# Rework of the cross-partition LayerNorm sum exchange through DRAM: layout of the scratch tensor, the put and got transfers, and their waits

A Trainium2 kernel in raw Bass, reviewed for correctness before it was run.

## The reference

~~~python
import numpy as np
import jax
import jax.numpy as jnp
def _softmax(x, axis=-1):
    return jax.nn.softmax(x, axis=axis)
def _gelu(x):
    return jax.nn.gelu(x, approximate=True)
def _silu(x):
    return jax.nn.silu(x)
def _sigmoid(x):
    return jax.nn.sigmoid(x)
def _layernorm(x, axis=-1, eps=1e-05):
    m = jnp.mean(x, axis=axis, keepdims=True)
    v = jnp.var(x, axis=axis, keepdims=True)
    return (x - m) / jnp.sqrt(v + eps)
def _scatter_add(tgt, idx, src, axis=0):
    return tgt.at[idx].add(src)
def _segment_sum(src, seg, n):
    return jax.ops.segment_sum(src, seg, n)
kernel_name = 'mk_sandwich_d1_jaxref_r8_631e5f'
def setup_inputs(seed: int=0):
    np.random.seed(seed)
    _w = jnp.asarray
    def _L0_attn_setup():
        import jax, jax.numpy as jnp
        import numpy as np
        B, N, E, HD = (4, 256, 256, 128)
        E2 = 2 * E
        EPS = 1e-06
        key = jax.random.key(seed)
        ks = jax.random.split(key, 7)
        s = 0.02
        return {'x': jax.random.normal(ks[0], (B, N, E), dtype=jnp.float32), 'Wq1': jax.random.normal(ks[1], (E, HD), dtype=jnp.float32) * s, 'Wq2': jax.random.normal(ks[2], (HD, E2), dtype=jnp.float32) * s, 'Wk1': jax.random.normal(ks[3], (E, HD), dtype=jnp.float32) * s, 'Wk2': jax.random.normal(ks[4], (HD, E2), dtype=jnp.float32) * s, 'Wv': jax.random.normal(ks[5], (E, E2), dtype=jnp.float32) * s, 'Wo': jax.random.normal(ks[6], (E2, E), dtype=jnp.float32) * s, 'norm_w': jnp.ones((E2,), dtype=jnp.float32)}
    _L0_attn_in = _L0_attn_setup()
    def _L0_ffn_setup():
        import jax, jax.numpy as jnp
        import numpy as np
        N_BLOCKS = 6
        DIM = 256
        HIDDEN = 4 * DIM
        LN_EPS = 1e-05
        W_SCALE = 0.02
        def _block(x, w1, b1, w2, b2):
            h = jax.nn.gelu(jnp.einsum('bsd,hd->bsh', x, w1) + b1, approximate=False)
            return jnp.einsum('bsh,dh->bsd', h, w2) + b2 + x
        def _layernorm(x, g, b):
            mu = jnp.mean(x, axis=-1, keepdims=True)
            var = jnp.mean(jnp.square(x - mu), axis=-1, keepdims=True)
            return (x - mu) * jax.lax.rsqrt(var + LN_EPS) * g + b
        key = jax.random.key(seed)
        ks = jax.random.split(key, 4)
        x = jax.random.normal(ks[0], (4, 256, DIM), dtype=jnp.float32)
        W1 = jax.random.normal(ks[1], (N_BLOCKS, HIDDEN, DIM), dtype=jnp.float32) * W_SCALE
        B1 = jnp.zeros((N_BLOCKS, HIDDEN), dtype=jnp.float32)
        W2 = jax.random.normal(ks[2], (N_BLOCKS, DIM, HIDDEN), dtype=jnp.float32) * W_SCALE
        B2 = jnp.zeros((N_BLOCKS, DIM), dtype=jnp.float32)
        LN_G = jnp.ones((N_BLOCKS - 1, DIM), dtype=jnp.float32)
        LN_B = jnp.zeros((N_BLOCKS - 1, DIM), dtype=jnp.float32)
        return {'x': x, 'W1': W1, 'B1': B1, 'W2': W2, 'B2': B2, 'LN_G': LN_G, 'LN_B': LN_B}
    _L0_ffn_in = _L0_ffn_setup()
    _d = {'L0_attn_x': _L0_attn_in['x'], 'L0_attn_Wq1': _L0_attn_in['Wq1'], 'L0_attn_Wq2': _L0_attn_in['Wq2'], 'L0_attn_Wk1': _L0_attn_in['Wk1'], 'L0_attn_Wk2': _L0_attn_in['Wk2'], 'L0_attn_Wv': _L0_attn_in['Wv'], 'L0_attn_Wo': _L0_attn_in['Wo'], 'L0_attn_norm_w': _L0_attn_in['norm_w'], 'L0_ffn_W1': _L0_ffn_in['W1'], 'L0_ffn_B1': _L0_ffn_in['B1'], 'L0_ffn_W2': _L0_ffn_in['W2'], 'L0_ffn_B2': _L0_ffn_in['B2'], 'L0_ffn_LN_G': _L0_ffn_in['LN_G'], 'L0_ffn_LN_B': _L0_ffn_in['LN_B']}
    _x0 = _d['L0_attn_x']
    _d['L0_attn_x'] = jax.random.normal(jax.random.fold_in(jax.random.key(seed), 1), (4, 512, 256), dtype=_x0.dtype)
    del _x0
    return _d
def reference(L0_attn_x, L0_attn_Wq1, L0_attn_Wq2, L0_attn_Wk1, L0_attn_Wk2, L0_attn_Wv, L0_attn_Wo, L0_attn_norm_w, L0_ffn_W1, L0_ffn_B1, L0_ffn_W2, L0_ffn_B2, L0_ffn_LN_G, L0_ffn_LN_B):
    def _L0_attn_ref(x, Wq1, Wq2, Wk1, Wk2, Wv, Wo, norm_w):
        import jax, jax.numpy as jnp
        import numpy as np
        B, N, E, HD = (4, 256, 256, 128)
        E2 = 2 * E
        EPS = 1e-06
        q = jax.nn.silu(x @ Wq1 @ Wq2)
        log_f_raw = x @ Wk1 @ Wk2
        v = x @ Wv
        f = jax.nn.sigmoid(log_f_raw)
        log_f = jax.nn.log_sigmoid(f)
        a = jnp.exp(log_f)
        k = 1.0 - a
        def combine(c1, c2):
            a1, b1 = c1
            a2, b2 = c2
            return (a1 * a2, a2 * b1 + b2)
        _, h = jax.lax.associative_scan(combine, (a, k * v), axis=1)
        out = q * h
        out = out * jax.lax.rsqrt(jnp.mean(out * out, axis=-1, keepdims=True) + EPS)
        out = out * norm_w
        return out @ Wo
    def _L0_ffn_ref(x, W1, B1, W2, B2, LN_G, LN_B):
        import jax, jax.numpy as jnp
        import numpy as np
        N_BLOCKS = 6
        DIM = 256
        HIDDEN = 4 * DIM
        LN_EPS = 1e-05
        W_SCALE = 0.02
        def _block(x, w1, b1, w2, b2):
            h = jax.nn.gelu(jnp.einsum('bsd,hd->bsh', x, w1) + b1, approximate=False)
            return jnp.einsum('bsh,dh->bsd', h, w2) + b2 + x
        def _layernorm(x, g, b):
            mu = jnp.mean(x, axis=-1, keepdims=True)
            var = jnp.mean(jnp.square(x - mu), axis=-1, keepdims=True)
            return (x - mu) * jax.lax.rsqrt(var + LN_EPS) * g + b
        for i in range(N_BLOCKS):
            x = _block(x, W1[i], B1[i], W2[i], B2[i])
            if i < N_BLOCKS - 1:
                x = _layernorm(x, LN_G[i], LN_B[i])
        return x
    x = L0_attn_x
    x = x + _layernorm(_L0_attn_ref(_layernorm(x, axis=-1), L0_attn_Wq1, L0_attn_Wq2, L0_attn_Wk1, L0_attn_Wk2, L0_attn_Wv, L0_attn_Wo, L0_attn_norm_w), axis=-1)
    x = x + _layernorm(_L0_ffn_ref(_layernorm(x, axis=-1), L0_ffn_W1, L0_ffn_B1, L0_ffn_W2, L0_ffn_B2, L0_ffn_LN_G, L0_ffn_LN_B), axis=-1)
    return x
_drawn_inputs = setup_inputs
def setup_inputs(seed=0):
    import zlib
    import numpy as np
    out = dict(_drawn_inputs(seed))
    spreads = {'L0_attn_norm_w': (1.0, 0.2),
     'L0_ffn_B1': (0.0, 0.1),
     'L0_ffn_B2': (0.0, 0.1),
     'L0_ffn_LN_G': (1.0, 0.2),
     'L0_ffn_LN_B': (0.0, 0.1)}
    factors = {'L0_attn_Wk1': 6.352, 'L0_attn_Wk2': 6.374}
    for name, (base, spread) in spreads.items():
        noise = np.random.default_rng([zlib.crc32(name.encode()), seed]).standard_normal(out[name].shape)
        drawn = base * np.exp(spread * noise) if base else spread * noise
        out[name] = jnp.asarray(drawn.astype(out[name].dtype))
    for name, factor in factors.items():
        out[name] = (out[name] * factor).astype(out[name].dtype)
    return out
~~~

## The kernel before

This version passed the check below.

Parts that the change does not touch are left out, as marked.

~~~python
import numpy as np
import concourse.bass as bass
from concourse import mybir
from contextlib import ExitStack
NT = 4
NB = 6
SPIN = 13
TAIL = 3
TOK = 512
LAG = 3
RING = 4
HR = 4
EPS_LN = 1e-5
EPS_RMS = 1e-6
L1_SLOT = (0, 1, 2, 1)
L3_SLOT = (3, 0, 3, 2)
F_SLOT = (1, 0, 3, 2)
MS_COUNT = (1, 2, 6, 10)
WHEN_HI = {(0, 2): 5, (0, 7): 6, (1, 6): 7, (2, 0): 8}
STEADY = (3, 1, 2, 0)
AW = {"q1": 0, "k1": 256, "q2": 512, "k2": 1024, "v": 1536, "o": 2560}
SIGNALS = """ldx00 ldx01 ldx02 ldx03 ldx1 ldx2 ldx3 ldw_q1 ldw_k1 ldw_q2 ldw_k2 ldw_v ldw_o ldid ldsmall
ldp0 ldp1 put1 got1 put2 got2 away0 away1 away2_0 away2_1 away3 tokens0 tokens1
tokens20 tokens21 tokens22 tokens23 tokens_last stored one consts idle_in nw sel w1_hi wq2_hi wk2_hi wv_hi wo_hi wq1_lo
wk1_lo wq2_lo wk2_lo wv_lo wo_lo wo_scaled bias wp_hi wp_lo f_st f_mv f_ve f_rs f_nm f_ng f_ct f_sc l1_st l1_mv l1_ve l1_ng l1_rs
l1_nb l1_nm l2_st l2_mv l2_ve l2_ng l2_rs l2_nb l2_nm x1 l3_st l3_mv l3_ve l3_ng l3_rs l3_nb l3_nm turn1 turn3
xhi1 xlo1 xhi3 xn xlo3 xhi xlo u uhi ulo zq tq q zk t1 t2 a v kv scan o ohi osq olo proj ssum sq_turn sq_part
rms ms mm1 ghi gf hlo mm2 y sum1 tr1 red1 tot1 mub ctr sqr sum2 tr2 red2 tot2 vae rsd rsb nn res swap swap_last pre
end z_st z_mv z_ve z_rs z_nm z_vs z_nb z_af z_ng z_ct fin0 fin1""".split()
class Awaiting:
    def __init__(self, engine):
        self.engine = engine
        self.passed = {}
    def wait_ge(self, semaphore, value):
        if self.passed.get(semaphore.name, 0) < value:
            self.passed[semaphore.name] = value
            self.engine.wait_ge(semaphore, value)
def both(ap):
    return ap.rearrange("p (k m) -> p k m", k=2)
def by_chunk(ap):
    return ap.rearrange("p (c m) -> p c m", c=4)
def by_block(ap):
    return ap.rearrange("p (b f) -> p b f", f=32)
def sandwich(nc, x, wq1, wk1, wq2, wk2, wv, wo, small, w1, w2, ident_in, out):
    f32 = mybir.dt.float32
    f32r = mybir.dt.float32r
    ALU = mybir.AluOpType
    ACT = mybir.ActivationFunctionType
    AX = mybir.AxisListType.X
    with ExitStack() as ctx:
        def sb(name, shape, dt=f32):
            return ctx.enter_context(nc.sbuf_tensor(name, shape, dt))
        X = sb("X", [128, NT, 4, 256])
        R = sb("R", [128, NT, 4, 256])
        XH = sb("XH", [128, 4, 2, TOK], f32r)
        XL = sb("XL", [128, 4, 2, TOK], f32r)
        WH = sb("WH", [128, 2, 4096], f32r)
        WL = sb("WL", [128, 2, 4096], f32r)
        STG = sb("STG", [128, 2, 1024])
        HH = sb("HH", [128, HR, TOK], f32r)
        HL = sb("HL", [128, HR, TOK], f32r)
        SM = sb("SM", [128, 84])
        NW, B1, BS, LG, LB = SM[:, 0:4], SM[:, 4:52], SM[:, 52:64], SM[:, 64:74], SM[:, 74:84]
        SA = sb("SA", [128, TOK])
        TB = sb("TB", [128, TOK])
        MB = sb("MB", [128, 2, TOK])
        P1 = sb("P1", [128, 2, 16])
        P2 = sb("P2", [128, 2, 16])
        G1 = sb("G1", [128, 2, 4, 16])
        G2 = sb("G2", [128, 2, 4, 16])
        MU = sb("MU", [128, 16])
        VS = sb("VS", [128, 16])
        VN = sb("VN", [128, 16])
        RN = sb("RN", [128, 16])
        FB = sb("FB", [128, TOK])
        AB = sb("AB", [128, 2, TOK])
        KB = sb("KB", [128, 2, TOK])
        QB = sb("QB", [128, 4, TOK])
        SB = sb("SB", [128, 4, TOK])
        UH = sb("UH", [128, 2, TOK], f32r)
        UL = sb("UL", [128, 2, TOK], f32r)
        OH = sb("OH", [128, 2, TOK], f32r)
        OL = sb("OL", [128, 2, TOK], f32r)
        ID = sb("ID", [128, 128])
        ONE = sb("ONE", [128, 1])
        WARM = sb("WARM", [128, 1])
        QU = sb("QU", [128, 1])
        MH = sb("MH", [128, 16])
        ST = sb("ST", [128, NT, 4, 6])
        MV = sb("MV", [128, NT, 4, 2])
        VE = sb("VE", [128, NT, 4])
        RS = sb("RS", [128, NT, 4])
        MS = sb("MS", [128, NT, 4])
        PR = sb("PR", [128, 16])
        SEL = sb("SEL", [128, 128])
        NM = sb("NM", [128, NT, 4])
        NBS = sb("NBS", [128, NT, 4])
        HALF = sb("HALF", [128, 1])
        IDLE = sb("IDLE", [128, 1], f32r)
        BK = [ctx.enter_context(nc.psum_tensor(f"BK{i}", [128, TOK], f32)) for i in range(8)]
        PA = [BK[6], BK[7]]
        ACC = [[BK[4], BK[5]], [BK[6], BK[7]]]
        END = [BK[4], BK[5], BK[2], BK[3]]
        TURNS = nc.dram_tensor("turns", (4, TOK, 256), f32, kind="Internal").ap()
        SUMS = nc.dram_tensor("sums", (4 * NB, 2, 128, 16), f32, kind="Internal").ap()
        S = {name: ctx.enter_context(nc.semaphore("s_" + name)) for name in SIGNALS}
        bank = {}
        raw = {"q1": R[:, 3, 0, :], "k1": R[:, 3, 1, :],
               "q2": R[:, 3, 2:4, :].rearrange("p a n -> p (a n)"),
               "k2": R[:, 2, 0:2, :].rearrange("p a n -> p (a n)"),
               "v": R[:, 1, :, :].rearrange("p a n -> p (a n)"),
               "o": STG[:, 0, :]}
        size = {"q1": 256, "k1": 256, "q2": 512, "k2": 512, "v": 1024, "o": 1024}
        def feat(t, k):
            return R[:, t, :, k * 128:(k + 1) * 128]
        def proj_bank(c):
            return PA[c // 2][:, (c % 2) * 256:(c % 2) * 256 + 256]
        def w_att(name, a, n):
            a += AW[name]
            return WH[:, 1, a:a + n], WL[:, 1, a:a + n]
        def w_ffn(b, a, n):
            return WH[:, b % 2, a:a + n], WL[:, b % 2, a:a + n]
        def acc_of(n):
            return ACC[0] if n < 2 else ACC[(n + 1) % 2]
        block = ctx.enter_context(nc.Block())
        @block.tensor
        def _(eng):
            pe = Awaiting(eng)
            freed = [None] * 8
            def claim(b):
                if freed[b]:
                    pe.wait_ge(*freed[b])
            def mm3(dst, pairs):
                todo = []
                for (sh, sl), (mh, ml) in pairs:
                    todo += [(sl, mh), (sh, ml), (sh, mh)]
                for i, (s, m) in enumerate(todo):
                    r = eng.matmul(dst, s, m, start=i == 0, stop=i == len(todo) - 1)
                return r
            def spin():
                pe.wait_ge(S["idle_in"], 1)
                for i in range(SPIN):
                    eng.matmul(PA[1][:, :], IDLE[:, :].to_broadcast([128, 128]), IDLE[:, :].to_broadcast([128, TOK]), start=True,
                               stop=True)
            def first_turn0(b):
                claim(b)
                pe.wait_ge(S["ldid"], 16)
                for c in range(2):
                    pe.wait_ge(S["f_sc"] if c else S["f_nm"], 1)
                    for k in range(2):
                        o = 256 * k + 128 * c
                        m = eng.transpose(BK[b][:, o:o + 128], R[:, 0, c, k * 128:(k + 1) * 128], ID[:, :])
                m.then_inc(S["turn1"], 1)
                bank["turn1", 0, 0] = BK[b]
                freed[b] = S["xlo1"], 1
            def first_turn1(b0, b1):
                claim(b0)
                claim(b1)
                pe.wait_ge(S["ldid"], 16)
                bank["turn1", 0, 1] = [BK[b0][:, 0:256], BK[b1][:, 0:256]]
                for c in (2, 3):
                    pe.wait_ge(S["f_nm"], c)
                    o = 128 * (c - 2)
                    for k in range(2):
                        m = eng.transpose(bank["turn1", 0, 1][k][:, o:o + 128], R[:, 0, c, k * 128:(k + 1) * 128], ID[:, :])
                        if c == 3:
                            m.then_inc(S["turn1"], 1)
                freed[b0] = S["xlo1"], 2
                freed[b1] = S["xlo1"], 3
            def first_hh(q, h, b):
                claim(b)
                pe.wait_ge(S["w1_hi"], 1)
                for k in range(2):
                    pe.wait_ge(S["xhi1"], 2 * h + k + 1)
                    eng.matmul(BK[b][:, 0:256], w_att(("q1", "k1")[q], 128 * k, 128)[0],
                               XH[:, L1_SLOT[0], k, 256 * h:256 * h + 256], start=(k == 0), stop=False)
                bank["u", 0, q, h] = BK[b]
                freed[b] = S["ulo"], 2 * h + q + 1
            def first_lh(q, h):
                pe.wait_ge(S["wq1_lo"] if q == 0 else S["wk1_lo"], 1)
                for k in range(2):
                    eng.matmul(bank["u", 0, q, h][:, 0:256], w_att(("q1", "k1")[q], 128 * k, 128)[1],
# ... lines 183 to 313 left out
            def last_mm2(j, chunks=range(4)):
                n = 4 * NB - 1
                blk, hs = NB - 1, (8 * n + j) % HR
                pe.wait_ge(S["hlo"], 8 * n + j + 1)
                pe.wait_ge(S["ghi"], 8 * n + j + 1)
# ... lines 319 to 351 left out
            mm2(3, 1); mm2(3, 2); mm2(3, 3); mm2(3, 4); mm1(3, 6, 2); mm1(3, 7, 0)
            for g in range(8 * 4, 8 * (4 * NB - 1)):
                mm1(g // 8, g % 8, STEADY[g % 4])
                mm2((g - LAG) // 8, (g - LAG) % 8)
            n = 4 * NB - 1
            for j in range(3):
                mm1(n, j, (3, 1, 0)[j])
# ... lines 359 to 372 left out
        def _(eng):
# ... lines 374 to 376 left out
            def sel():
                ve.wait_ge(S["ldid"], 16)
                eng.tensor_reduce(SEL[:, :].rearrange("p (h i) -> p h i", h=4),
                                  ID[:, :].rearrange("p (g i) -> p i g", g=4).unsqueeze(1).to_broadcast([128, 4, 32, 4]),
                                  AX, ALU.add).then_inc(S["sel"], 1)
            def f_st(c):
# ... lines 383 to 433 left out
                ve.wait_ge(S["xn"], 2 * t + k + 1)
                eng.tensor_tensor(XL[:, L3_SLOT[t], k, :], bank["turn3", t, k][:, :],
                                  XH[:, L3_SLOT[t], k, :].bitcast(f32), ALU.subtract).then_inc(S["xlo3"], 1)
            def ulo(t, q):
                ve.wait_ge(S["uhi"], 2 * t + q + 3)
                ve.wait_ge(S["zq"] if q == 0 else S["zk"], 4 * t)
                eng.tensor_tensor(UL[:, q, :], bank["u", t, q][:, :], UH[:, q, :].bitcast(f32),
                                  ALU.subtract).then_inc(S["ulo"], 1)
            def q(t, m):
                ve.wait_ge(S["tq"], 4 * t + m + 1)
                eng.scalar_tensor_tensor(QB[:, m, :], QB[:, m, :], 1.0, bank["zq", t, m][:, :],
                                         ALU.add, ALU.mult).then_inc(S["q"], 1)
            def kv(t, m):
                p, vb = m % 2, bank["v", t, m]
                ve.wait_ge(S["v"], 4 * t + m + 1)
                if t < 2:
                    ve.wait_ge(S["a"], 4 * t + m + 1)
                else:
                    ve.wait_ge(S["t2"], 4 * (t - 2) + m + 1)
                eng.scalar_tensor_tensor(vb[:, :], (AB if t < 2 else KB)[:, p, :], -1.0, vb[:, :],
                                         ALU.add, ALU.mult).then_inc(S["kv"], 1)
            def scan(t, m):
                vb = bank["v", t, m]
                ve.wait_ge(S["kv"], 4 * t + m + 1)
                ve.wait_ge(S["a"], 4 * t + m + 1)
                eng.tensor_tensor_scan(vb[:, :], AB[:, m % 2, :], vb[:, :], 0.0, ALU.mult, ALU.add).then_inc(S["scan"], 1)
            def o(t, m):
                ve.wait_ge(S["scan"], 4 * t + m + 1)
                ve.wait_ge(S["q"], 4 * t + m + 1)
                eng.tensor_tensor(QB[:, m, :], QB[:, m, :], bank["v", t, m][:, :], ALU.mult).then_inc(S["o"], 1)
            def olo(t, m):
                p, i = m % 2, 4 * t + m
                ve.wait_ge(S["ohi"], i + 1)
                if i >= 2:
                    ve.wait_ge(S["proj"], i - 1)
                eng.tensor_tensor(OL[:, p, :], QB[:, m, :], OH[:, p, :].bitcast(f32), ALU.subtract).then_inc(S["olo"], 1)
            def to_ms(t):
                return EPS_LN / 512, (4 if t < 2 else 16) * EPS_RMS * EPS_LN, ALU.mult, ALU.add
            def ms(t, h=None):
                ve.wait_ge(S["rms"], t + 1)
                if h is None:
                    eng.tensor_scalar(MS[:, t, :], bank["rms", t][:, 0:4], *to_ms(t)).then_inc(S["ms"], 1)
                    return
                rows = slice(32 * h, 32 * h + 32)
                eng.tensor_scalar(MS[rows, t, :], bank["rms", t][rows, 0:16].rearrange("p (c h) -> p h c", h=4)[:, h, :],
                                  *to_ms(t)).then_inc(S["ms"], 1)
            def sq_turn(t):
                ve.wait_ge(S["ssum"], 3 * t + 3)
                eng.transpose(SB[:, 1, :], SB[:, 0, :]).then_inc(S["sq_turn"], 1)
            def sq_part(t):
                ve.wait_ge(S["sq_turn"], t - 1)
                if t > 2:
                    ve.wait_ge(S["rms"], t)
                eng.tensor_reduce(PR[:, :], by_block(SB[:, 1, :]), AX, ALU.add).then_inc(S["sq_part"], 1)
            def hlo(n, j):
                g = 8 * n + j
                ve.wait_ge(S["gf"], g + 1)
                if g >= HR:
                    ve.wait_ge(S["mm2"], g - HR + 1)
                eng.tensor_tensor(HL[:, g % HR, :], bank["mm1", n, j][:, :], HH[:, g % HR, :].bitcast(f32),
                                  ALU.subtract).then_inc(S["hlo"], 1)
            def y(n, k):
                b, t = n // 4, n % 4
                ve.wait_ge(S["mm2"], 8 * n + 8)
                ve.wait_ge(S["ldsmall"], 16)
                ve.wait_ge(S["bias"], 1)
                eng.scalar_tensor_tensor(feat(t, k), by_chunk(acc_of(n)[k][:, :]), BS[:, 2 * b + k:2 * b + k + 1],
                                         feat(t, k), ALU.add, ALU.add).then_inc(S["y"], 1)
            def tr1(n):
                ve.wait_ge(S["sum1"], n + 1)
                if n:
                    ve.wait_ge(S["red2"], n)
                eng.transpose(TB[:, :], SA[:, :]).then_inc(S["tr1"], 1)
            def red1(n):
                ve.wait_ge(S["tr1"], n + 1)
                eng.tensor_reduce(P1[:, n % 2, :], by_block(TB[:, :]), AX, ALU.add).then_inc(S["red1"], 1)
            def tot1(n):
                ve.wait_ge(S["got1"], 64 * n + 64)
                if n:
                    ve.wait_ge(S["mub"], n)
                eng.tensor_reduce(MU[:, :], G1[:, n % 2].rearrange("p g b -> p b g"), AX, ALU.add).then_inc(S["tot1"], 1)
            def mub(n):
                ve.wait_ge(S["tot1"], n + 1)
                if n:
                    ve.wait_ge(S["ctr"], 2 * n)
                eng.transpose(by_block(MB[:, 0, :]),
                              MU[:, :].unsqueeze(2).to_broadcast([128, 16, 32])).then_inc(S["mub"], 1)
            def ctr(n, k):
                t = n % 4
                ve.wait_ge(S["mub"], n + 1)
                ve.wait_ge(S["y"], 2 * n + k + 1)
                eng.scalar_tensor_tensor(feat(t, k), by_chunk(MB[:, 0, :]), -1.0 / 256, feat(t, k),
                                         ALU.mult, ALU.add).then_inc(S["ctr"], 1)
            def tr2(n):
                ve.wait_ge(S["sum2"], n + 1)
                eng.transpose(TB[:, :], SA[:, :]).then_inc(S["tr2"], 1)
            def red2(n):
                ve.wait_ge(S["tr2"], n + 1)
                eng.tensor_reduce(P2[:, n % 2, :], by_block(TB[:, :]), AX, ALU.add).then_inc(S["red2"], 1)
            def tot2(n):
                ve.wait_ge(S["got2"], 64 * n + 64)
                if n:
                    ve.wait_ge(S["vae"], n)
                eng.tensor_reduce(VS[:, :], G2[:, n % 2].rearrange("p g b -> p b g"), AX, ALU.add).then_inc(S["tot2"], 1)
            def vae(n):
                ve.wait_ge(S["tot2"], n + 1)
                if n:
                    ve.wait_ge(S["rsd"], n)
                eng.tensor_scalar(VN[:, :], VS[:, :], 1.0 / 256, EPS_LN, ALU.mult, ALU.add).then_inc(S["vae"], 1)
            def rsb(n):
                ve.wait_ge(S["rsd"], n + 1)
                if n:
                    ve.wait_ge(S["nn"], 2 * n)
                eng.transpose(by_block(MB[:, 1, :]),
                              RN[:, :].unsqueeze(2).to_broadcast([128, 16, 32])).then_inc(S["rsb"], 1)
            def nn(n, k):
                b, t = n // 4, n % 4
                ve.wait_ge(S["rsb"], n + 1)
                ve.wait_ge(S["ldsmall"], 16)
                ve.wait_ge(S["sqr"], 2 * n + k + 1)
                eng.scalar_tensor_tensor(feat(t, k), feat(t, k), LG[:, 2 * b + k:2 * b + k + 1], by_chunk(MB[:, 1, :]),
                                         ALU.mult, ALU.mult).then_inc(S["nn"], 1)
            def xlo(n, k):
                b, t = n // 4, n % 4
                ve.wait_ge(S["xhi"], 2 * n + k + 1)
                eng.scalar_tensor_tensor(by_chunk(XL[:, F_SLOT[t], k, :]), feat(t, k), LB[:, 2 * b + k:2 * b + k + 1],
                                         by_chunk(XH[:, F_SLOT[t], k, :].bitcast(f32)),
                                         ALU.add, ALU.subtract).then_inc(S["xlo"], 1)
            def swap(t, k):
                ve.wait_ge(S["y"], 2 * (4 * NB - 4 + t) + k + 1)
                ve.wait_ge(S["red2"], 4 * NB - 4)
                if t == 1:
                    ve.wait_ge(S["away0"], 128)
                elif t == 2:
                    ve.wait_ge(S["away1"], 128)
                eng.transpose(by_chunk((SA, TB)[k][:, :]), feat(t, k)).then_inc(S["swap"], 1)
            def swap_last(k):
                t = NT - 1
                ve.wait_ge(S["res"], k + 1)
                ve.wait_ge(S["o"], 16)
                eng.transpose(by_chunk(QB[:, k, :]), feat(t, k)).then_inc(S["swap_last"], 1)
            def z_st(n, c):
                t = n % 4
                if t == NT - 1:
                    ve.wait_ge(S["end"], c + 1)
                    src = END[c][:, 0:256]
                else:
                    ve.wait_ge(S[f"tokens2{c}"] if t == 2 else S[f"tokens{t}"], 16)
                    src = R[:, t, c, :]
                eng.bn_stats(ST[:, t, c, :], src).then_inc(S["z_st"], 1)
            def z_mv(n, c):
                t = n % 4
                ve.wait_ge(S["z_st"], 4 * t + c + 1)
                eng.bn_aggr(MV[:, t, c, :], ST[:, t, c, :]).then_inc(S["z_mv"], 1)
            def z_vs(c):
                t = NT - 1
                ve.wait_ge(S["z_mv"], 4 * t + c + 1)
                eng.tensor_scalar(VE[:, t, c:c + 1], MV[:, t, c, 1:2], EPS_LN, 1.0,
                                  ALU.add, ALU.mult).then_inc(S["z_vs"], 1)
            def z_nb(c):
                ve.wait_ge(S["z_rs"], 4 * 2 + c + 1)
                eng.scalar_tensor_tensor(NBS[:, 2, c:c + 1], MV[:, 2, c, 0:1], -1.0, RS[:, 2, c:c + 1],
                                         ALU.mult, ALU.mult).then_inc(S["z_nb"], 1)
            def z_nm(n, c):
                t = n % 4
                ve.wait_ge(S["z_rs"], 4 * t + c + 1)
                eng.tensor_scalar(R[:, t, c, :], R[:, t, c, :], MV[:, t, c, 0:1], RS[:, t, c:c + 1],
                                  ALU.subtract, ALU.mult).then_inc(S["z_nm"], 1)
            def fin0(t, c):
                if t < 2:
                    ve.wait_ge(S["z_nm"], 4 * t + c + 1)
                    r = eng.tensor_tensor(R[:, t, c, :], R[:, t, c, :], X[:, t, c, :], ALU.add)
                else:
                    ve.wait_ge(S["z_ct"], c + 1 if t == 2 else c + 3)
                    ve.wait_ge(S["z_rs"], 4 * t + c + 1)
                    if t == NT - 1:
                        ve.wait_ge(S["pre"], 4)
                    src = R[:, t, c, :] if t == 2 else END[c][:, 0:256]
# ... lines 612 to 649 left out
            hlo(5, 6); rsb(3); tot1(4); hlo(5, 7); nn(3, 0); nn(3, 1); xlo(3, 0); xlo(3, 1)
            for n in range(6, 4 * NB - 3):
                hlo(n, 0)
                mub(n - 2)
# ... lines 654 to 690 left out
        def _(eng):
# ... lines 692 to 871 left out
            def res(k):
                ac.wait_ge(S["xlo"], 2 * (4 * NB - 5) + k + 1)
                ac.wait_ge(S["bias"], 1)
                ac.wait_ge(S["ldsmall"], 16)
                eng.activation(feat(NT - 1, k), feat(NT - 1, k), ACT.Identity,
                               bias=BS[:, 2 * NB - 2 + k:2 * NB - 1 + k]).then_inc(S["res"], 1)
            def pre(c):
                ac.wait_ge(S["tokens_last"], 16)
                ac.wait_ge(S["y"], 2 * (4 * NB - 2))
                if c == 2:
                    ac.wait_ge(S["hlo"], 8 * (4 * NB - 2) + 7)
                elif c == 3:
                    ac.wait_ge(S["hlo"], 8 * (4 * NB - 1) + 1)
                eng.activation(END[c][:, 0:256], R[:, NT - 1, c, :], ACT.Copy).then_inc(S["pre"], 1)
            def away2_1(g):
# ... lines 887 to 937 left out
            ghi(4, 5); ghi(4, 6); gf(4, 5); ghi(4, 7); gf(4, 6); gf(4, 7); wp_hi(10)
            for n in range(5, 4 * NB - 2):
                xhi(n - 3, 0)
                xhi(n - 3, 1)
                for j in range(8):
# ... lines 943 to 947 left out
                    piece = WHEN_HI.get((n % 4, j))
                    if piece is not None and n < 4 * NB - 4:
                        wp_hi(4 * (n // 4) + piece)
            xhi(19, 0); ghi(22, 0); res(0); gf(22, 0); ghi(22, 1); ghi(22, 2); gf(22, 1); xhi(19, 1); gf(22, 2)
# ... lines 952 to 958 left out
        def _(eng):
# ... lines 960 to 1003 left out
            def wo_scaled():
                po.wait_ge(S["ldw_o"], 16)
                po.wait_ge(S["nw"], 1)
                wide = STG[:, 0, :].rearrange("p (m n) -> p m n", m=4)
                eng.tensor_tensor(wide, wide, NW[:, :].unsqueeze(2).to_broadcast([128, 4, 256]),
                                  ALU.mult).then_inc(S["wo_scaled"], 1)
            def bias():
# ... lines 1011 to 1082 left out
                eng.tensor_tensor(SA[:, :], SA[:, :], TB[:, :], ALU.add).then_inc(S["sum2"], 1)
            def rsd(n):
                po.wait_ge(S["vae"], n + 1)
                if n:
                    po.wait_ge(S["rsb"], n)
                eng.tensor_tensor(RN[:, :], VN[:, :], MH[:, :], ALU.pow).then_inc(S["rsd"], 1)
            def z_ve(n, c):
                t = n % 4
                po.wait_ge(S["z_mv"], 4 * t + c + 1)
                plus_eps(VE[:, t, c:c + 1], MV[:, t, c, 1:2]).then_inc(S["z_ve"], 1)
            def z_rs(n, c):
                t = n % 4
                if t < NT - 1:
                    po.wait_ge(S["z_ve"], 4 * t + c + 1)
                else:
                    po.wait_ge(S["z_vs"], c + 1)
                eng.tensor_tensor(RS[:, t, c:c + 1], VE[:, t, c:c + 1], MH[:, 0:1], ALU.pow).then_inc(S["z_rs"], 1)
            def fin1(t, c):
                if t == 2:
                    po.wait_ge(S["z_af"], c - 1)
                else:
                    po.wait_ge(S["z_nm"], 4 * t + c + 1)
                eng.tensor_tensor(R[:, t, c, :], R[:, t, c, :], X[:, t, c, :], ALU.add).then_inc(S["fin1"], 1)
            idle_in(); mhalf(); half(); quarter(); f_rs(0); f_rs(1); wk1_lo(); wq1_lo(); wq2_lo(); wk2_lo(); wv_lo()
            nw_minus(); wo_scaled(); l1_ve(1); l1_rs(1); l1_ng(1); l1_nb(1); wo_lo(); wp_lo(1, 0); wp_lo(1, 1)
            ssum(0, 1); ssum(0, 2); l1_ve(2); l1_ng(2); bias(); l1_rs(2); l1_nb(2); ssum(0, 3); wp_lo(2, 0)
            wp_lo(2, 1); l2_ve(0); l2_ng(0); l2_rs(0); l2_nb(0); x1(0, 0); x1(0, 1); x1(0, 2); wp_lo(3, 0); x1(0, 3)
            ssum(1, 1); wp_lo(3, 1); l3_ng(0); l3_ve(0); l3_rs(0); l3_nb(0); wp_lo(4, 0); ssum(1, 2); ssum(1, 3)
            wp_lo(4, 1); l1_ve(3); l2_ng(1); l2_ve(1); l2_rs(1); l2_nb(1); l1_rs(3); x1(1, 0); l1_ng(3); x1(1, 1)
            l1_nb(3); x1(1, 2); x1(1, 3); l3_ve(1); l3_rs(1); l3_ng(1); l3_nb(1); ssum(2, 1); ssum(2, 2); ssum(2, 3)
            l2_ng(2); l2_ve(2); l2_rs(2); l2_nb(2); sum1(0); x1(2, 0); x1(2, 1); x1(2, 2); ssum(3, 1); x1(2, 3)
            l3_ng(2); l3_ve(2); l3_rs(2); l3_nb(2); ssum(3, 2); ssum(3, 3); sum2(0); l2_ve(3); l2_ng(3); l2_rs(3)
            l2_nb(3); x1(3, 0); x1(3, 1); x1(3, 2); x1(3, 3); l3_ve(3); l3_rs(3); l3_ng(3); l3_nb(3); wp_lo(5, 0)
            sum1(1); wp_lo(5, 1); wp_lo(6, 0); wp_lo(6, 1); rsd(0); wp_lo(7, 0); wp_lo(7, 1); wp_lo(8, 0); sum2(1)
            wp_lo(8, 1)
            for n in range(2, 4 * NB - 4):
                p = 4 * (n // 4)
                sum1(n)
                rsd(n - 1)
                if n % 4 == 3 and n < 4 * NB - 8:
                    wp_lo(p + 10, 0)
                    wp_lo(p + 10, 1)
                if n % 4 == 0:
                    wp_lo(p + 7, 0)
                    wp_lo(p + 7, 1)
                sum2(n)
                if n % 4 == 0:
                    wp_lo(p + 8, 0)
                    wp_lo(p + 8, 1)
                if n % 4 == 2 and n < 4 * NB - 8:
                    wp_lo(p + 9, 0)
                    wp_lo(p + 9, 1)
            rsd(19); z_ve(20, 0); z_ve(20, 1); z_rs(20, 0); z_ve(20, 2); z_rs(20, 1); z_ve(20, 3); z_rs(20, 2)
            fin1(0, 1); z_ve(21, 0); z_rs(20, 3); z_rs(21, 0); z_ve(21, 1); z_rs(21, 1); fin1(0, 3); z_ve(21, 2)
            z_rs(21, 2); z_ve(21, 3); z_rs(21, 3); fin1(1, 1); z_ve(22, 0); z_rs(22, 0); z_ve(22, 1); z_ve(22, 2)
            z_rs(22, 1); z_ve(22, 3); fin1(1, 3); z_rs(22, 2); z_rs(22, 3); fin1(2, 2); z_rs(23, 0); fin1(2, 3)
            z_rs(23, 1); z_rs(23, 2); z_rs(23, 3)
        @block.sync
        def _(eng):
            sp = Awaiting(eng)
            srcs = {"q1": wq1, "k1": wk1, "q2": wq2, "k2": wk2, "v": wv, "o": wo}
            def ldx0(c):
                eng.dma_start(X[:, 0, c, :], x[0][:, c, :]).then_inc(S[f"ldx0{c}"], 16)
            def ldx(t):
                eng.dma_start(X[:, t, :, :], x[t]).then_inc(S[f"ldx{t}"], 16)
            def ldw(w):
                eng.dma_start(raw[w], srcs[w]).then_inc(S["ldw_" + w], 16)
            def ldp(p):
                b, i = (p - 1) // 4, (p - 1) % 4
                if p == 2:
                    sp.wait_ge(S["wo_lo"], 1)
                elif p > 2:
                    sp.wait_ge(S["wp_lo"], 2 * (p - 2))
                src = (w1 if i < 2 else w2)[b][:, (i % 2) * 1024:(i % 2) * 1024 + 1024]
                eng.dma_start(STG[:, p % 2, :], src).then_inc(S["ldp1"] if p % 2 else S["ldp0"], 16)
            def put1(n):
                sp.wait_ge(S["red1"], n + 1)
                eng.dma_start(SUMS[n, 0], P1[:, n % 2, :]).then_inc(S["put1"], 16)
            def got1(n):
                sp.wait_ge(S["put1"], 16 * n + 16)
                if n:
                    sp.wait_ge(S["tot1"], n)
                for h in range(4):
                    eng.dma_start(G1[32 * h:32 * h + 32, n % 2],
                                  SUMS[n, 0].rearrange("(g q) b -> q g b", g=4)).then_inc(S["got1"], 16)
            def put2(n):
                sp.wait_ge(S["red2"], n + 1)
                eng.dma_start(SUMS[n, 1], P2[:, n % 2, :]).then_inc(S["put2"], 16)
            def got2(n):
                sp.wait_ge(S["put2"], 16 * n + 16)
                if n:
                    sp.wait_ge(S["tot2"], n)
                for h in range(4):
                    eng.dma_start(G2[32 * h:32 * h + 32, n % 2],
                                  SUMS[n, 1].rearrange("(g q) b -> q g b", g=4)).then_inc(S["got2"], 16)
            def away(place, k):
                rows = TURNS[place].rearrange("(b j) f -> j b f", j=32)
                if place == 3:
                    sp.wait_ge(S["swap_last"], k + 1)
                    tmp, gone = QB[:, k, :], S["away3"]
                else:
                    sp.wait_ge(S["swap"], 2 * place + k + 1)
                    tmp, gone = (SA, TB)[k], (S["away0"], S["away1"], S["away2_0"])[place]
                for g in range(4):
                    a = 128 * k + 32 * g
                    eng.dma_start(rows[:, :, a:a + 32],
                                  tmp[32 * g:32 * g + 32].rearrange("j (b i) -> j b i", i=32)).then_inc(gone, 16)
            def tokens(place, t):
                sp.wait_ge((S["away0"], S["away1"], None, S["away3"])[place], 128)
                eng.dma_start(R[:, t, :, :], TURNS[place].rearrange("(c p) f -> p c f", c=4)).then_inc(
                    S[f"tokens{place}"] if place < 2 else S["tokens_last"], 16)
            def chunk_tokens(c):
                sp.wait_ge(S["away2_0"], 64)
                sp.wait_ge(S["away2_1"], 64)
                eng.dma_start(R[:, 2, c, :], TURNS[2][128 * c:128 * c + 128, :]).then_inc(S[f"tokens2{c}"], 16)
            def stored(t, c):
                if t < 2:
                    sp.wait_ge(S["fin1"] if c % 2 else S["fin0"], 2 * t + c // 2 + 1)
                elif t == 2:
                    sp.wait_ge(S["fin0"] if c < 2 else S["fin1"], 5 + c % 2)
                else:
                    sp.wait_ge(S["fin0"], 7 + c)
                eng.dma_start(out[t][:, c, :], R[:, t, c, :]).then_inc(S["stored"], 16)
            ldx0(0)
            ldx0(2)
            ldw("q1")
            ldw("k1")
            eng.dma_start(ID[:, :], ident_in).then_inc(S["ldid"], 16)
            ldw("q2")
            ldw("k2")
            ldw("v")
            eng.dma_start(SM[:, :], small).then_inc(S["ldsmall"], 16)
            ldw("o")
            ldx(1)
            ldx(2)
            ldx(3)
            for p in range(1, 5):
                ldp(p)
            put1(0)
            got1(0)
            put2(0)
            ldp(5)
            got2(0)
            ldp(6)
            ldp(7)
            put1(1)
            got1(1)
            ldp(8)
            put2(1)
            got2(1)
            for n in range(2, 4 * NB - 4):
                p = 4 * (n // 4)
                put1(n)
                if n % 4 == 3 and n < 4 * NB - 8:
                    ldp(p + 10)
                got1(n)
                if n % 4 == 2 and n < 4 * NB - 8:
                    ldp(p + 9)
                if n % 4 == 0:
                    ldp(p + 8)
                put2(n)
                got2(n)
                if n % 4 == 3 and n < 4 * NB - 8:
                    ldp(p + 11)
            away(0, 0); away(0, 1); tokens(0, 0); away(1, 0); away(1, 1); tokens(1, 1); away(3, 0); stored(0, 0)
            away(3, 1); tokens(3, 3); stored(0, 1); away(2, 0); chunk_tokens(0); chunk_tokens(1); chunk_tokens(2)
            chunk_tokens(3); stored(0, 2); stored(0, 3); stored(1, 0); stored(1, 1); stored(1, 2); stored(1, 3)
            stored(2, 0); stored(2, 1); stored(2, 2); stored(2, 3); stored(3, 0); stored(3, 1); stored(3, 2)
            stored(3, 3)
            sp.wait_ge(S["stored"], 256)
def kernel(**inputs):
    import concourse.bacc as bacc
# ... lines 1255 to 1277 left out
    for name, v in feat.items():
        v = np.ascontiguousarray(v)
        arrays[f"in_{name}"] = v
        args.append(nc.dram_tensor(f"in_{name}", v.shape, mybir.dt.from_np(v.dtype), kind="ExternalInput").ap())
    out = nc.dram_tensor("out_0", (4, 128, 4, 256), mybir.dt.float32, kind="ExternalOutput").ap()
# ... lines 1283 to 1287 left out
~~~

## The change

Each FFN LayerNorm collects per-partition partial sums, writes them to a DRAM scratch tensor and reads them back so that all four 32-partition groups hold all four groups' partials. The change stores the scratch as 32 rows of 64 values, with the four groups side by side in a row. The read-back then becomes one transfer with a broadcast source instead of four transfers, one per destination group. The vector engine's waits drop from 64 to 16 counts per trip to match.

~~~diff
--- before.py
+++ after.py
@@ -101,9 +101,9 @@
         PA = [BK[6], BK[7]]
         ACC = [[BK[4], BK[5]], [BK[6], BK[7]]]
         END = [BK[4], BK[5], BK[2], BK[3]]
         TURNS = nc.dram_tensor("turns", (4, TOK, 256), f32, kind="Internal").ap()
-        SUMS = nc.dram_tensor("sums", (4 * NB, 2, 128, 16), f32, kind="Internal").ap()
+        SUMS = nc.dram_tensor("sums", (4 * NB, 2, 32, 64), f32, kind="Internal").ap()
         S = {name: ctx.enter_context(nc.semaphore("s_" + name)) for name in SIGNALS}
         bank = {}
         raw = {"q1": R[:, 3, 0, :], "k1": R[:, 3, 1, :],
                "q2": R[:, 3, 2:4, :].rearrange("p a n -> p (a n)"),
@@ -507,9 +507,9 @@
             def red1(n):
                 ve.wait_ge(S["tr1"], n + 1)
                 eng.tensor_reduce(P1[:, n % 2, :], by_block(TB[:, :]), AX, ALU.add).then_inc(S["red1"], 1)
             def tot1(n):
-                ve.wait_ge(S["got1"], 64 * n + 64)
+                ve.wait_ge(S["got1"], 16 * n + 16)
                 if n:
                     ve.wait_ge(S["mub"], n)
                 eng.tensor_reduce(MU[:, :], G1[:, n % 2].rearrange("p g b -> p b g"), AX, ALU.add).then_inc(S["tot1"], 1)
             def mub(n):
@@ -530,9 +530,9 @@
             def red2(n):
                 ve.wait_ge(S["tr2"], n + 1)
                 eng.tensor_reduce(P2[:, n % 2, :], by_block(TB[:, :]), AX, ALU.add).then_inc(S["red2"], 1)
             def tot2(n):
-                ve.wait_ge(S["got2"], 64 * n + 64)
+                ve.wait_ge(S["got2"], 16 * n + 16)
                 if n:
                     ve.wait_ge(S["vae"], n)
                 eng.tensor_reduce(VS[:, :], G2[:, n % 2].rearrange("p g b -> p b g"), AX, ALU.add).then_inc(S["tot2"], 1)
             def vae(n):
@@ -1156,26 +1156,24 @@
                 src = (w1 if i < 2 else w2)[b][:, (i % 2) * 1024:(i % 2) * 1024 + 1024]
                 eng.dma_start(STG[:, p % 2, :], src).then_inc(S["ldp1"] if p % 2 else S["ldp0"], 16)
             def put1(n):
                 sp.wait_ge(S["red1"], n + 1)
-                eng.dma_start(SUMS[n, 0], P1[:, n % 2, :]).then_inc(S["put1"], 16)
+                eng.dma_start(SUMS[n, 0].rearrange("q (g b) -> g q b", g=4), P1[:, n % 2, :]).then_inc(S["put1"], 16)
             def got1(n):
                 sp.wait_ge(S["put1"], 16 * n + 16)
                 if n:
                     sp.wait_ge(S["tot1"], n)
-                for h in range(4):
-                    eng.dma_start(G1[32 * h:32 * h + 32, n % 2],
-                                  SUMS[n, 0].rearrange("(g q) b -> q g b", g=4)).then_inc(S["got1"], 16)
+                eng.dma_start(G1[:, n % 2].rearrange("p g b -> p (g b)"),
+                              SUMS[n, 0].unsqueeze(0).to_broadcast([4, 32, 64])).then_inc(S["got1"], 16)
             def put2(n):
                 sp.wait_ge(S["red2"], n + 1)
-                eng.dma_start(SUMS[n, 1], P2[:, n % 2, :]).then_inc(S["put2"], 16)
+                eng.dma_start(SUMS[n, 1].rearrange("q (g b) -> g q b", g=4), P2[:, n % 2, :]).then_inc(S["put2"], 16)
             def got2(n):
                 sp.wait_ge(S["put2"], 16 * n + 16)
                 if n:
                     sp.wait_ge(S["tot2"], n)
-                for h in range(4):
-                    eng.dma_start(G2[32 * h:32 * h + 32, n % 2],
-                                  SUMS[n, 1].rearrange("(g q) b -> q g b", g=4)).then_inc(S["got2"], 16)
+                eng.dma_start(G2[:, n % 2].rearrange("p g b -> p (g b)"),
+                              SUMS[n, 1].unsqueeze(0).to_broadcast([4, 32, 64])).then_inc(S["got2"], 16)
             def away(place, k):
                 rows = TURNS[place].rearrange("(b j) f -> j b f", j=32)
                 if place == 3:
                     sp.wait_ge(S["swap_last"], k + 1)
~~~

## The check

The check is the build for the chip, then a run in the instruction-level simulator with its race detector on. The run must end, and the outputs must be finite and agree with the reference within bounds. The ways it can end:

A. it passes
B. a data race: two accesses to the same memory (SBUF, PSUM or DRAM) that nothing orders, a PSUM bank conflict among them
C. a semaphore race: a wait that different increments can meet, or an increment or clear that is not ordered with a wait and can change what the wait sees
D. deadlock or hang: instructions wait on each other for ever, whether the build finds the cycle, the simulator stops, or the run times out
E. NaN or inf turns up in an output or on the way
F. wrong values: finite, but they differ from the reference by more than the check allows
G. a read of memory that was never written or still holds another tile's data, or an access out of bounds
H. the build refuses the kernel: no space, an operand or instruction that the hardware rules do not allow, or a check of the builder such as low-precision accumulation
I. the chip stops the program with an error

## The review, before the run

**Layout.** The old path stored `P1[32g+q, b]` at row 32g+q. It read that back as `G1[32h+q, g, b]` for each h.

The new put views `SUMS[n, 0]` as `"q (g b) -> g q b"`, shape [4, 32, 16]. Walked in order against `P1[:, n % 2, :]` ([128, 16]), partition 32g+q lands at row q, columns 16g to 16g+15. The new got walks source [4, 32, 64] with a zero step in front against destination [128, 64]. Partition 32h+q therefore receives row q, and column 16g+b is `P1[32g+q, b]`. This equals the old `G1`, so `tot1` and `tot2` reduce the same four numbers in the same order. No numerics change.

**Coverage and bounds.** The put writes 4·32·16 = 2048 words, all of the 32·64 block, so got reads no unwritten DRAM. The `SUMS[n, 0]` and `SUMS[n, 1]` blocks are disjoint and each n has its own. `G1[:, n % 2]` is a contiguous [4, 16] run per partition, so merging to `p (g b)` is valid, and all 128·64 elements are written.

**Semaphore counts.** got1 is now one transfer per n, +16, for n = 0..19, reaching 320. `tot1(n)` waits for 16n+16, at most 320. got2 and `tot2` match the same way. put1 and put2 still add 16 each, and `got1` still waits for `16 * n + 16`. The visible code has no other waiter on got1 or got2; the unseen engine bodies are a small residual risk.

**One increment source per wait.** `got1(n)` first waits `S["tot1"]` ≥ n. `tot1(n-1)` itself waited for got1 ≥ 16n, so only one got1 is ever in flight. put1(n+1) is issued after got1(n), which waited for put1(n). The Trainium skill's DMA page says a transfer on few engines gets its remaining counts posted at once, and only the full 16 means landed. The leading dimension of 4 probably limits these transfers to four engines. Because no second transfer shares the count, the waits remain sound.

**Buffer reuse.**
- `G1` slot n%2 was last read by `tot1(n-2)`, and got1(n) waits for `tot1(n-1)`.
- `P1` slot n%2 was last read by put1(n-2). That is complete before got1(n-2), hence before `tot1(n-2)`. In the visible vector order, that op comes ahead of `red1(n)`.
- `SUMS` read after write is ordered by the put wait on the same issuing queue, by semaphore and not by queue order.

**Deadlock.** The sync engine's issue order is unchanged, and each got still depends on one earlier put and the previous tot. No new cycle appears.

**Least trusted place.** The two sides of each transfer now differ in shape: [4, 32, 16] against [128, 16], and [4, 32, 64] against [128, 64]. Every transfer visible in the old version had equal shapes. If the builder demands equality, the build stops here.

If instead it splits the SBUF side to [4, 32, …], a later dimension would step whole partitions. The DMA page says this mis-addresses.

Against this, the same page picks the engine count from the outer sizes of both access patterns separately. It also speaks of a leading zero-stride broadcast of c copies confining a transfer, and of measured transfers whose two sides are split differently. Each side can therefore carry its own dimensions. Element counts agree (2048 and 8192), as do the innermost runs (16 and 64 words). Both patterns stay within three dimensions. The SBUF sides keep all 128 partitions in dim 0, and a repeated source is allowed. `unsqueeze(...).to_broadcast(...)` is already used elsewhere; using it on dim 0 of a DRAM pattern should be ordinary.

No ordering or arithmetic fault remains, only acceptance of the unequal shapes.

A 0.72, B 0.03, C 0.02, D 0.02, E 0.01, F 0.05, G 0.02, H 0.12, I 0.01

Forecast: A

## The result

The version passed the check. It also gave the right result on a Trainium2 chip.

## Which parts matter

Each of these was run through the same check:

- the change without its part at lines 1160 to 1160 (from `eng.dma_start(SUMS[n, 0], P1[:, n % 2, :]).then_inc(S["put1"], 16)`) of the kernel before: gave wrong values ("output 0 (4, 512, 256): relative error 4.338e-02 (under 2e-2 is asked for); farthest at (2, 355, 156): -3.0538811683654785 for -4.785477638244629")
- the change without its part at lines 1165 to 1170 (from `for h in range(4):`) of the kernel before: read memory that it had not written, or went out of bounds ("RuntimeError: Attempt to read data for sbuf tensor G1 (id: 21) accessed memory that's partially uninitialized")
- the change without its part at lines 1175 to 1177 (from `for h in range(4):`) of the kernel before: failed with a semaphore race ("SemaphoreRace: DVE (I-4071) waits for semaphore $120 s_got2 >= 16, which can be met by SP (I-7492) (incremented it to 16) and also by SP (I-7495) (incremented it to 64): on hardware the wait may pass after either.")

## Why

The change holds because four things changed together: the scratch layout, the put, the got and the vector engine's waits. The review's index arithmetic agrees with the runs.

**Layout.** `SUMS[n, 0].rearrange("q (g b) -> g q b", g=4)` is walked against `P1[:, n % 2, :]`. Partition 32g+q lands in row q, columns 16g to 16g+15. The got gives row q to partition 32h+q for every h, so `tot1` adds `P1` rows q, 32+q, 64+q and 96+q, as before.

The run that kept the old put1 shows the slip. A plain [32, 64] block takes partition p at flat word 16p, which is row p//4, columns 16·(p%4). Partition 1 then lands in row 0 instead of row 1, and partition 0 sums partials 0, 1, 2, 3 instead of 0, 32, 64, 96. All 2048 words are still written and nothing is misordered, so only the comparison caught it: "relative error 4.338e-02 (under 2e-2 is asked for)".

**Unequal shapes.** This was the review's open question. The passing build accepts [4, 32, 16] against [128, 16] and [4, 32, 64] against [128, 64]. The run with the old put1 also got through the build with [32, 64] against [128, 16]. The right values show that the elements were paired in order; in the code the SBUF side keeps its 128 partitions in dim 0.

**Counts.** Each got is now one transfer of 16 counts, and `tot1` waits for `16 * n + 16`. With the old got2 loop, four transfers add 64 counts per trip. The tool then reports that "s_got2 >= 16" can be met at 16 and also at 64, a semaphore race.

With lines 1165 to 1170 kept, the old got1 loop stays and so does the old put2. `tot1(0)` may pass after the first of the four transfers, which covers partitions 0 to 31, yet it reads all 128. That fits the message that `G1` is "partially uninitialized". The run reverts two things, but the message names only `G1`, which put2 does not touch.

The opposite slip is one got per trip with the old wait of 64 (not run). In code order, got1(0) supplies 16 counts and the next increment is got1(1), which stands behind `sp.wait_ge(S["tot1"], n)`. `tot1(0)` would wait for 64 counts while got1(1) waits for `tot1(0)`, so the kernel would hang.

**Reuse.** `got1(n)` waits for `tot1(n-1)`, which waited for all 16 counts of got1(n-1). Only one got1 is in flight, and the `G1` half it fills was last read by `tot1(n-2)`. `SUMS` has its own block per n, and `S["put1"]` orders its read after its write. The got2 path has the same form with `tot2` and `put2`.

**Not settled.** The old put2 alone was not run. No timing is shown. By the Trainium skill's DMA page, an outermost dimension of 4 limits a transfer to at most four engines, which affects speed and not the result.

## On a chip

The result states that this version was also right on a Trainium2 chip, so the main question left by the simulator, whether the transfers with differently shaped sides address the same bytes on hardware, is answered for that run. The Trainium skill's DMA page supports the waits: only the full 16 means the data has landed, and the code keeps one got per semaphore in flight. How fast the chip ran is shown by nothing here.

## The review in hindsight

The forecast was right. The deciding steps were the row-by-row mapping that ends in "This equals the old `G1`" and the finding that "only one got1 is ever in flight". The run with the old put1 bears out the first, and the runs with the old got loops bear out the need for matching counts.

Its doubt about unequal shapes was fair, and the reason it gave for acceptance held.

One step is overstated. For `P1` reuse it says "In the visible vector order, that op comes ahead of `red1(n)`". No call of `red1` appears in the printed part of the vector engine's sequence, so that order could not be read off there. The change does not touch that order, and the kernel before passed with it, which is the argument the step should have used.

## What to carry to other kernels

When a DRAM scratch layout changes, map one partition's words through the write and the read with numbers. A transfer with equal element counts but the wrong walk order can write every word, raise no race and show only as wrong values, as the run with the old put1 did. When several transfers are merged into one, change every wait on their semaphore in the same step, since a wait for 16 against four increments of 16 gave a semaphore race in one run and a read of unwritten memory in another. The build accepted transfers whose two sides differ in shape here; for such a transfer, check that the sides pair up in flat order as intended and that the SBUF side keeps its partitions in dim 0.
